# A change to a kernel

A Trainium2 kernel in Tile for eight cores. Each change is traced through the code before it is run; then its result is given, and at the end why.

## The inputs

From the reference program:

~~~python
kernel_name = 'mk_decoder_postln_d1_seqx_r4_881427'
~~~

The reference program's inputs, by name, type and shape, before any split over the cores:

~~~text
x: bfloat16 [16, 128, 256]
ctx_1024: bfloat16 [16, 128, 256]
L0_attn_Q_w: bfloat16 [16, 256, 64]
L0_attn_Q_b: bfloat16 [16, 64]
L0_attn_K_w: bfloat16 [16, 256, 64]
L0_attn_K_b: bfloat16 [16, 64]
L0_attn_V_w: bfloat16 [16, 256, 64]
L0_attn_V_b: bfloat16 [16, 64]
L0_attn_O_w: bfloat16 [16, 64, 256]
L0_attn_O_b: bfloat16 [256]
L0_xattn_Wq: bfloat16 [256, 1024]
L0_xattn_Wkv: bfloat16 [256, 2048]
L0_xattn_Wout: bfloat16 [1024, 256]
L0_xattn_bout: bfloat16 [256]
L0_ffn_gate_w: bfloat16 [8, 256]
L0_ffn_up_w: bfloat16 [8, 256, 256]
L0_ffn_up_b: bfloat16 [8, 256]
L0_ffn_down_w: bfloat16 [8, 256, 256]
L0_ffn_down_b: bfloat16 [8, 256]
L0_ffn_sh_up_w: bfloat16 [256, 256]
L0_ffn_sh_up_b: bfloat16 [256]
L0_ffn_sh_down_w: bfloat16 [256, 256]
L0_ffn_sh_down_b: bfloat16 [256]
~~~

## The kernel

This version passes the check below.

~~~python
from concourse import mybir, bass
from concourse.libnrt import CoreAddress, get_dma_mask_from_physical, logical_to_physical_core_id
F32 = mybir.dt.float32
BF = mybir.dt.bfloat16
AF = mybir.ActivationFunctionType
ALU = mybir.AluOpType
AX = mybir.AxisListType
SH = ("core_a", "core_b", "hbm")
B, S, D, H, DH, E = 2, 128, 256, 16, 64, 8
EPS = 1e-5
NEG = -1.0e5
DVE_MASK = ((0, 0, 0), (0, 0, 1), (0, 1, 0), (0, 1, 1), (1, 0, 0), (1, 0, 1), (1, 1, 0), (1, 1, 1),)
ON_ACT = """
qc02 qc01 qc00 kc00 qc12 qc10 qc11 qc13 kc11 kc10 ctc vc001 vc010 vc011 vc101 at01 xoc0 vc110 at10 xoc1 at11 xtc1
"""
ORDER = """
wu wu wu wu xtr0 xtr1 xc0 qbt xc1 Q0 qbc K0 qc03 qc02 qc01 qc00 Q1 kc01 kc00 S_00 qc12 K1 qc10 mx000 qc11 qc13 mx001
rt kc11 wvt N000 kc10 wvc N001 rtc T00 S_01 ex001 ctr mx010 wvm ex000 sl001 ctc mx011 sl000 N010 S_10 wmc N011 mx100
share T01 V00 ex010 mx101 ex011 V01 sl010 vc000 vc001 sl011 V10 vc010 vc011 A001 vc100 vc101 A011 A000 A010 rc001
rc011 oa0 rc000 nm001 N101 nm000 N100 T10 rc010 nm011 tr00 nm010 ex100 S_11 at00 ex101 tr01 sl100 mx111 o00 at01 sl101
xo0 mx110 o01 xoc0 N111 ls00 N110 A100 la00 A101 T11 rc100 lv00 rc101 nm100 V11 lp00 ex111 nm101 r0 ex110 tr10 sl111
vc111 vc110 ls01 at10 sl110 A111 xo1 la01 tsilu rc111 lv01 nm111 A110 lp01 oa1 rc110 o10 nm110 x2_0 xoc1 tr11 xt0 at11
y0 xtc0 g0 u04 gmx0 o11 gnh0 si08 gsel0 u02 gth0 ls10 gas0 d04 gd0 la10 si04 u00 gr0 lv10 ges0 lp10 si05 grd0 u01 gcb0
si00 r1 u03 si03 ls11 bc0 si02 la11 bt0 lv11 cbc0 lp11 si01 btc0 si07 x2_1 yb0 w02 si06 xt1 y1 w01 d02 xtc1 w00 w03 g1
d01 gmx1 gsel1 u11 gnh1 gth1 d03 gas1 gd1 si13 gr1 u13 ges1 si12 grd1 gcb1 u10 si16 bc1 si17 bt1 d00 si10 cbc1 u14
si11 btc1 u12 w11 si18 w13 yb1 d11 w10 si14 ls02 d13 si15 la02 d10 lv02 w12 tln lp02 d14 d12 f0 ls12 la12 ll12 le12 f1
"""
def input_shard_spec():
    return {"x": (SH, None, None), "ctx_1024": (SH, None, None), "L0_xattn_Wkv": (SH, None)}
def to_rank0(arm, rank):
    first = arm.logical - arm.logical % 8
    src, dst = (logical_to_physical_core_id(first + r, arm.node_id_4) for r in (rank, 0))
    to = CoreAddress.from_physical(dst)
    return to.pnc, to.rid, get_dma_mask_from_physical(src, dst)
def kernel(tc, ins, outs):
    nc = tc.nc
    out = outs[0]
    I = {k.replace("L0_", ""): v[tuple(slice(None) for _ in v.shape)] for k, v in ins.items()}
    with tc.sbuf_pool(name="w", bufs=1) as wp, tc.psum_pool(name="ps", bufs=6) as pp, tc.psum_pool(
        name="acc", bufs=1
    ) as ap, tc.sbuf_pool(name="work", bufs=2) as kp:
        def W(shape, name, dt=BF):
            return wp.tile(shape, dt, name=name)
        def PS(shape, dt=F32):
            return pp.tile(shape, dt, name="ps", tag="ps")
        warm = W([128, 512], "warm")
        nc.vector.memset(warm[:], 0.0)
        x_sb = W([S, B, D], "x_sb")
        nc.sync.dma_start(out=x_sb[:], in_=I["x"].rearrange("b t d -> t b d"))
        vbr = W([128, 512], "vbr")
        nc.vector.memset(vbr[:], 0.0)
        qkv = {n: W([128, 2, 4, 4, DH], "w" + n) for n in "QKV"}
        for half in range(2):
            for n in "QKV":
                src = I[f"attn_{n}_w"].rearrange("(g r h) (p j) d -> g r p h (j d)", g=2, r=2, j=4)
                for r, eng in ((0, nc.sync), (1, nc.scalar if half == 0 else nc.sync)):
                    eng.dma_start(
                        out=qkv[n][64 * r : 64 * r + 64, half].rearrange("p h j d -> p h (j d)"), in_=src[half, r]
                    )
        ident = W([128, 128], "ident")
        nc.gpsimd.memset(ident[:], 1.0)
        nc.gpsimd.affine_select(
            ident[:], ident[:], pattern=[[-1, 128]], compare_op=ALU.is_equal, fill=0.0, base=0, channel_multiplier=1
        )
        brow = W([8, 128], "brow")
        nc.gpsimd.dma_start(out=brow[:], in_=I["attn_Q_b"].rearrange("(c a) d -> c (a d)", a=2))
        for r in range(2):
            nc.gpsimd.dma_start(
                out=vbr[64 * r : 64 * r + 1].rearrange("p (g f) -> p g f", g=2),
                in_=I["attn_V_b"].rearrange("(g r h) d -> r g (h d)", g=2, r=2)[r : r + 1],
            )
        mask = W([128, 4, 128], "mask")
        nc.gpsimd.memset(mask[:], 0.0)
        nc.gpsimd.affine_select(
            mask[:], mask[:], pattern=[[0, 4], [-1, 128]], compare_op=ALU.is_ge, fill=NEG, base=0, channel_multiplier=1
        )
        ones = W([128, 128], "ones")
        nc.gpsimd.memset(ones[:], 1.0)
        nident = W([128, 128], "nident")
        nc.gpsimd.tensor_scalar(nident[:], ident[:], -1.0, None, op0=ALU.mult)
        vv = W([128, B, H, DH + 1], "vv")
        nc.gpsimd.memset(vv[:, :, :, DH : DH + 1], 1.0)
        epsb = W([128, 1], "epsb", F32)
        nc.gpsimd.memset(epsb[:], EPS)
        mhalf = W([128, 1], "mhalf", F32)
        nc.gpsimd.memset(mhalf[:], -0.5)
        nc.scalar.preload_act_table(AF.Exp)
        wv_sb = W([32, H * DH], "wv_sb")
        nc.sync.dma_start(out=wv_sb[:], in_=I["xattn_Wkv"][:, H * DH :])
        wxo = W([128, 8, D], "wxo")
        nc.sync.dma_start(out=wxo[:], in_=I["xattn_Wout"].rearrange("(c p) m -> p c m", p=128))
        ctx_sb = W([S, B, D], "ctx_sb")
        nc.sync.dma_start(out=ctx_sb[:], in_=I["ctx_1024"].rearrange("b t d -> t b d"))
        wo = W([128, 8, D], "wo")
        nc.sync.dma_start(out=wo[:], in_=I["attn_O_w"].rearrange("(c a) d m -> (a d) c m", a=2))
        up = W([128, 9, 2, D], "up")
        dn = W([128, 9, 2, D], "dn")
        for nm, t in (("up", up), ("down", dn)):
            nc.sync.dma_start(out=t[:, 8], in_=I[f"ffn_sh_{nm}_w"].rearrange("(p j) h -> p j h", j=2))
            for e in range(0, 8, 4):
                nc.sync.dma_start(
                    out=t[:, e : e + 4], in_=I[f"ffn_{nm}_w"][e : e + 4].rearrange("e (p j) h -> p e j h", j=2)
                )
        ob = W([1, D], "ob")
        nc.gpsimd.dma_start(out=ob[:], in_=I["attn_O_b"].rearrange("(o d) -> o d", o=1))
        bo = W([1, D], "bo")
        nc.gpsimd.dma_start(out=bo[:], in_=I["xattn_bout"].rearrange("(o d) -> o d", o=1))
        rows = W([17, D], "rows")
        nc.gpsimd.dma_start(out=rows[0:8, :], in_=I["ffn_up_b"][:, :])
        nc.gpsimd.dma_start(out=rows[8:9, :], in_=I["ffn_sh_up_b"].rearrange("(o d) -> o d", o=1))
        nc.gpsimd.dma_start(out=rows[9:17, :], in_=I["ffn_gate_w"][:, :])
        dnb = W([9, D], "dnb")
        nc.gpsimd.dma_start(out=dnb[0:8, :], in_=I["ffn_down_b"][:, :])
        nc.gpsimd.dma_start(out=dnb[8:9, :], in_=I["ffn_sh_down_b"].rearrange("(o d) -> o d", o=1))
        combT = W([9, B * S], "combT")
        nc.gpsimd.memset(combT[:], 1.0)
        ops = {}
        def op(*keys):
            def add(fn):
                for key in keys:
                    name = fn.__name__ + "".join(map(str, key))
                    ops[name] = lambda fn=fn, key=key: fn(*key)
                return fn
            return add
        BS = [(b,) for b in range(B)]
        GS = [(g,) for g in range(2)]
        UNITS = [(b, g) for b in range(B) for g in range(2)]
        HALVES = [(b, g, par) for b, g in UNITS for par in range(2)]
        ps = {}
        rr = [slice(0, 64), slice(64, 128)]
        def tok(b):
            return slice(b * S, (b + 1) * S)
        xT = W([128, 4, B * S], "xT")
        qb = W([128, 8], "qb", F32)
        qT = W([128, 8, B * S], "qT")
        kT = W([128, 8, B * S], "kT")
        attn = W([128, B, H * DH], "attn")
        attnT = W([128, B, 8, S], "attnT")
        def copy(name, dst, src):
            if name in ON_ACT.split():
                nc.scalar.activation(dst, src, AF.Identity)
            else:
                nc.vector.tensor_copy(dst, src)
        @op((0,), (1,))
        def xtr(h):
            ps["x", h] = PS([128, 2, B * S], BF)
            for j in range(2):
                for b in range(B):
                    for r in range(2):
                        nc.tensor.transpose(ps["x", h][rr[r], j, tok(b)], x_sb[:, b, 2 * h + j :: 4], ident[:])
        @op((0,), (1,))
        def xc(h):
            copy("xc%d" % h, xT[:, 2 * h : 2 * h + 2], ps["x", h][:])
        @op(())
        def qbt():
            ps["qb"] = PS([128, 8], BF)
            nc.tensor.transpose(ps["qb"][:], brow[:], ident[0:8, 0:8])
        @op(())
        def qbc():
            nc.vector.tensor_copy(qb[:], ps["qb"][:])
        def qk(n, g):
            p = ps[n, g] = [PS([128, 2, B * S]) for _ in range(2)]
            for j in range(4):
                for i in range(2):
                    for r in range(2):
                        for a in range(2):
                            nc.tensor.matmul(
                                p[r][rr[a], i, :], qkv[n][rr[r], g, 2 * i + a, j, :], xT[rr[r], j, :],
                                start=i == 0 and j == 0, stop=i == 1 and j == 3,
                            )
        @op(*GS)
        def Q(g):
            qk("Q", g)
        @op(*GS)
        def K(g):
            qk("K", g)
        @op(*[(g, i) for g in range(2) for i in range(4)])
        def qc(g, i):
            c = 4 * g + i
            src = ps["Q", g][i // 2][:, i % 2, :]
            if "qc%d%d" % (g, i) in ON_ACT.split():
                nc.scalar.activation(qT[:, c, :], src, AF.Identity, bias=qb[:, c : c + 1], scale=1.0)
            else:
                nc.vector.tensor_scalar(qT[:, c, :], src, qb[:, c : c + 1], None, op0=ALU.add)
        @op(*[(g, r) for g in range(2) for r in range(2)])
        def kc(g, r):
            c = 4 * g + 2 * r
            copy("kc%d%d" % (g, r), kT[:, c : c + 2, :], ps["K", g][r][:])
        @op(*UNITS)
        def V(b, g):
            p = ps["V", b, g] = [PS([128, 4, DH]) for _ in range(2)]
            for j in range(4):
                for r in range(2):
                    nc.tensor.matmul(
                        p[r][:], xT[rr[r], j, tok(b)], qkv["V"][rr[r], g, :, j, :], start=j == 0, stop=False
                    )
            for r in range(2):
                nc.tensor.matmul(
                    p[r][:].rearrange("p h d -> p (h d)"), ones[rr[r], :], vbr[rr[r], 256 * g : 256 * g + 256],
                    start=False, stop=True,
                )
        @op(*[(b, g, r) for b, g in UNITS for r in range(2)])
        def vc(b, g, r):
            h = 8 * g + 4 * r
            copy("vc%d%d%d" % (b, g, r), vv[:, b, h : h + 4, 0:DH], ps["V", b, g][r][:])
        @op(*HALVES)
        def M(b, g, par):
            p = ps["S", b, g, par] = PS([128, 4, 128])
            nc.tensor.matmul(p[:], ident[:], mask[:], start=True, stop=False)
        @op(*UNITS)
        def S_(b, g):
            for par in range(2):
                if (b, g, par) in DVE_MASK:
                    ps["S", b, g, par] = PS([128, 4, 128])
            for i in range(4):
                for par in range(2):
                    c = 4 * g + i
                    nc.tensor.matmul(
                        ps["S", b, g, par][:, i, :], qT[rr[par], c, tok(b)], kT[rr[par], c, tok(b)],
                        start=i == 0 and (b, g, par) in DVE_MASK, stop=i == 3,
                    )
        scr = W([128, 4, 128], "scr")
        @op(*HALVES)
        def mx(b, g, par):
            t = ps["mx", b, g, par] = kp.tile([128, 4], BF, name="mx", bufs=8)
            p = ps["S", b, g, par]
            if (b, g, par) not in DVE_MASK:
                nc.vector.tensor_reduce(t[:], p[:], axis=AX.X, op=ALU.max)
                return
            for i in range(4):
                nc.vector.tensor_tensor_reduce(
                    scr[:, i], p[:, i], mask[:, 0], 1.0, -3.0e38, ALU.add, ALU.max, t[:, i : i + 1]
                )
        @op(*HALVES)
        def N(b, g, par):
            t = ps["T", b, g, par] = PS([128, 4, 128])
            m = ps["mx", b, g, par]
            for i in range(4):
                nc.tensor.matmul(t[:, i, :], m[:, i : i + 1].broadcast_to([128, 128]), nident[:], start=i == 0, stop=False)
        @op(*UNITS)
        def T(b, g):
            for i in range(4):
                for par in range(2):
                    c = 4 * g + i
                    nc.tensor.matmul(
                        ps["T", b, g, par][:, i, :], kT[rr[par], c, tok(b)], qT[rr[par], c, tok(b)], start=False, stop=i == 3
                    )
        @op(*HALVES)
        def ex(b, g, par):
            p = ps["p", b, g, par] = kp.tile([128, 4, 128], BF, name="pe", bufs=8)
            nc.scalar.activation(p[:], ps["T", b, g, par][:], AF.Exp, scale=0.125)
        @op(*HALVES)
        def sl(b, g, par):
            p = ps["p", b, g, par]
            nc.gpsimd.affine_select(
                p[:], p[:], pattern=[[0, 4], [1, 128]], compare_op=ALU.is_ge, fill=0.0, base=0, channel_multiplier=-1
            )
        @op(*HALVES)
        def A(b, g, par):
            po = ps["A", b, g, par] = PS([128, 4, DH + 1])
            for i in range(4):
                nc.tensor.matmul(
                    po[:, i, :], ps["p", b, g, par][:, i, :], vv[:, b, 8 * g + 2 * i + par, :], start=i == 0, stop=i == 3
                )
        @op(*HALVES)
        def rc(b, g, par):
            t = ps["rc", b, g, par] = kp.tile([128, 4, 1], F32, name="rc", bufs=8)
            nc.vector.reciprocal(t[:], ps["A", b, g, par][:, :, DH : DH + 1])
        @op(*HALVES)
        def nm(b, g, par):
            po = ps["A", b, g, par]
            nc.vector.tensor_tensor(
                attn[:, b, 512 * g : 512 * g + 512].rearrange("p (i a d) -> p i a d", a=2, d=DH)[:, :, par, :],
                po[:, :, 0:DH], ps["rc", b, g, par][:].broadcast_to([128, 4, DH]), op=ALU.mult,
            )
        @op(*UNITS)
        def tr(b, g):
            pt = ps["at", b, g] = PS([128, 4, S], BF)
            for c in range(4):
                nc.tensor.transpose(pt[:, c, :], attn[:, b, (4 * g + c) * 128 : (4 * g + c + 1) * 128], ident[:])
        @op(*UNITS)
        def at(b, g):
            copy("at%d%d" % (b, g), attnT[:, b, 4 * g : 4 * g + 4], ps["at", b, g][:])
        wvT = W([128, 8, 32], "wvT")
        wm = W([32, D], "wm")
        wvo = W([128, 2, D], "wvo")
        cT = W([128, 2, B * S], "cT")
        @op(())
        def wvt():
            ps["wt"] = PS([128, 8, 32], BF)
            for c in range(8):
                nc.tensor.transpose(ps["wt"][:, c, :], wv_sb[:, c * 128 : (c + 1) * 128], ident[0:32, 0:32])
        @op(())
        def wvc():
            copy("wvc", wvT[:], ps["wt"][:])
        @op(())
        def wvm():
            p = ps["wm"] = PS([32, D])
            for c in range(8):
                nc.tensor.matmul(p[:], wvT[:, c, :], wxo[:, c, :], start=c == 0, stop=c == 7)
        @op(())
        def wmc():
            copy("wmc", wm[:], ps["wm"][:])
        @op(())
        def share():
            inc = cc.remote_dma_broadcast_einops(
                wvo[:], wm[:].rearrange_multi_partition("(p j) f -> p j f", j=2), remote_sem=cc.sems[B],
                repeat="R p j f -> S (R p) j f",
            )
            cc.wait_inc(cc.sems[B], inc, acquire=[wvo[:]])
        @op(())
        def ctr():
            pt = ps["c"] = PS([128, 2, B * S], BF)
            for j in range(2):
                for b in range(B):
                    nc.tensor.transpose(pt[:, j, tok(b)], ctx_sb[:, b, j::2], ident[:])
        @op(())
        def ctc():
            copy("ctc", cT[:], ps["c"][:])
        @op(*BS)
        def xo(b):
            p = ps["xo", b] = PS([128, D])
            nc.tensor.matmul(p[:], ones[0:1], bo[:], start=True, stop=False)
            for j in range(2):
                nc.tensor.matmul(p[:], cT[:, j, tok(b)], wvo[:, j, :], start=False, stop=j == 1)
        xos = W([128, B, D], "xos", F32)
        @op(*BS)
        def xoc(b):
            copy("xoc%d" % b, xos[:, b], ps["xo", b][:])
        x2 = W([128, B, D], "x2")
        x2T = W([128, 2, B * S], "x2T")
        @op(*BS)
        def oa(b):
            p = ps["o", b] = ap.tile([128, D], F32, name="acc", tag="acc%d" % b)
            nc.tensor.matmul(p[:], ident[:], x_sb[:, b], start=True, stop=False)
            nc.tensor.matmul(p[:], ones[0:1], ob[:], start=False, stop=False)
        @op(*UNITS)
        def o(b, g):
            for c in range(4 * g, 4 * g + 4):
                nc.tensor.matmul(ps["o", b][:], attnT[:, b, c, :], wo[:, c, :], start=False, stop=c == 7)
        LN = [(b, k) for b in range(B) for k in range(3)]
        r2 = {}
        def ln_src(b, k):
            return (ps["o", b] if k == 0 else r2[b] if k == 1 else ps["y", b])[:]
        @op(*LN)
        def ls(b, k):
            t = ps["st", b, k] = kp.tile([128, 6], F32, name="st", bufs=4)
            nc.vector.bn_stats(t[:], ln_src(b, k))
        @op(*LN)
        def la(b, k):
            t = ps["mv", b, k] = kp.tile([128, 2], F32, name="mv", bufs=4)
            nc.vector.bn_aggr(t[:], ps["st", b, k][:])
        @op(*LN)
        def lv(b, k):
            t = ps["ve", b, k] = kp.tile([128, 1], F32, name="ve", bufs=4)
            nc.vector.tensor_scalar(t[:], ps["mv", b, k][:, 1:2], EPS, None, op0=ALU.add)
        @op(*LN)
        def lp(b, k):
            t = ps["rs", b, k] = kp.tile([128, 1], F32, name="rs", bufs=4)
            nc.gpsimd.tensor_tensor(t[:], ps["ve", b, k][:], mhalf[:], op=ALU.pow)
        @op((1, 2))
        def ll(b, k):
            t = ps["lg"] = kp.tile([128, 1], F32, name="lg")
            nc.scalar.activation(t[:], ps["mv", b, k][:, 1:2], AF.Ln, bias=epsb[:], scale=1.0)
        @op((1, 2))
        def le(b, k):
            t = ps["rs", b, k] = kp.tile([128, 1], F32, name="rs", bufs=4)
            nc.scalar.activation(t[:], ps["lg"][:], AF.Exp, scale=-0.5)
        @op(*BS)
        def r(b):
            r2[b] = kp.tile([128, D], F32, name="r2")
            nc.vector.scalar_tensor_tensor(
                r2[b][:], ps["o", b][:], ps["rs", b, 0][:], xos[:, b], op0=ALU.mult, op1=ALU.add
            )
        @op(*BS)
        def x2_(b):
            nc.vector.tensor_scalar(
                x2[:, b], r2[b][:], ps["mv", b, 1][:, 0:1], ps["rs", b, 1][:], op0=ALU.subtract, op1=ALU.mult
            )
        @op(*BS)
        def xt(b):
            pt = ps["x2T", b] = PS([128, 2, S], BF)
            for j in range(2):
                nc.tensor.transpose(pt[:, j, :], x2[:, b, j::2], ident[:])
        @op(*BS)
        def xtc(b):
            copy("xtc%d" % b, x2T[:, :, tok(b)], ps["x2T", b][:])
        ub = W([128, 2, 9], "ub", F32)
        gT = W([128, 2, 8], "gT")
        comb = W([128, B, E], "comb")
        @op(())
        def rt():
            pt = ps["rows"] = PS([128, 2, 18], BF)
            for j in range(2):
                nc.tensor.transpose(pt[:, j, 0:17], rows[:, j::2], ident[0:17, 0:17])
        @op(())
        def rtc():
            nc.vector.tensor_copy(ub[:], ps["rows"][:, :, 0:9])
            nc.vector.tensor_copy(gT[:], ps["rows"][:, :, 9:17])
        def small(name, b, w=E):
            t = ps[name, b] = kp.tile([128, w], F32, name=name)
            return t[:]
        @op(*BS)
        def g(b):
            pg = ps["g", b] = PS([128, E])
            for j in range(2):
                nc.tensor.matmul(pg[:], x2T[:, j, tok(b)], gT[:, j, :], start=j == 0, stop=j == 1)
        @op(*BS)
        def gmx(b):
            nc.vector.max(small("top", b), ps["g", b][:])
        @op(*BS)
        def gnh(b):
            nc.vector.tensor_scalar(small("nh", b, 1), ps["top", b][:, 0:1], -0.5, None, op0=ALU.mult)
        @op(*BS)
        def gth(b):
            nc.scalar.activation(small("th", b), ps["g", b][:], AF.Tanh, bias=ps["nh", b][:], scale=0.5)
        @op(*BS)
        def gsel(b):
            nc.vector.tensor_scalar(
                small("sel", b), ps["g", b][:], ps["top", b][:, 1:2], 1e-20, op0=ALU.is_ge, op1=ALU.add
            )
        @op(*BS)
        def gd(b):
            nc.vector.tensor_scalar(small("dn1", b), ps["th", b][:], -1.0, 1.0, op0=ALU.mult, op1=ALU.add)
        @op(*BS)
        def gr(b):
            nc.vector.reciprocal(ps["dn1", b][:], ps["dn1", b][:])
        @op(*BS)
        def gas(b):
            nc.vector.scalar_tensor_tensor(
                small("as", b), ps["th", b][:], 1.0, ps["sel", b][:], op0=ALU.add, op1=ALU.mult
            )
        @op(*BS)
        def ges(b):
            dd = small("dd", b, 1)
            nc.vector.scalar_tensor_tensor(
                small("es", b), ps["as", b][:], 1.0, ps["dn1", b][:], op0=ALU.mult, op1=ALU.mult, accum_out=dd
            )
        @op(*BS)
        def grd(b):
            nc.vector.reciprocal(small("rd", b, 1), ps["dd", b][:])
        @op(*BS)
        def gcb(b):
            nc.vector.tensor_scalar(comb[:, b], ps["es", b][:], ps["rd", b][:], None, op0=ALU.mult)
        cb = W([128, B, E, S], "cb")
        hT = W([128, B, 9, 2, S], "hT")
        hs = W([128, B, 8, 2, S], "hs")
        PAIRS = [(b, k) for b in range(B) for k in range(5)]
        def pair(k):
            return range(2 * k, min(2 * k + 2, 9))
        @op(*BS)
        def bc(b):
            p = ps["cb", b] = PS([128, E, S], BF)
            for e in range(E):
                nc.tensor.transpose(p[:, e, :], comb[:, b, e : e + 1].broadcast_to([128, 128]), ident[:])
        @op(*BS)
        def cbc(b):
            copy("cbc%d" % b, cb[:, b], ps["cb", b][:])
        @op(*BS)
        def bt(b):
            ps["ct", b] = PS([8, S], BF)
            nc.tensor.transpose(ps["ct", b][:], comb[:, b], ident[:])
        @op(*BS)
        def btc(b):
            nc.vector.tensor_copy(combT[0:8, tok(b)], ps["ct", b][:])
        @op(*PAIRS)
        def u(b, k):
            p = ps["u", b, k] = PS([128, 2, 2, S])
            for i, e in enumerate(pair(k)):
                for jj in range(2):
                    for j in range(2):
                        nc.tensor.matmul(
                            p[:, i, jj, :], up[:, e, j, jj::2], x2T[:, j, tok(b)], start=j == 0, stop=j == 1
                        )
        @op(*[(b, e) for b in range(B) for e in range(9)])
        def si(b, e):
            for jj in range(2):
                nc.scalar.activation(
                    hT[:, b, e, jj, :], ps["u", b, e // 2][:, e % 2, jj, :], AF.Silu, bias=ub[:, jj, e : e + 1], scale=1.0
                )
        @op(*[(b, k) for b, k in PAIRS if k < 4])
        def w(b, k):
            es = slice(2 * k, 2 * k + 2)
            nc.vector.tensor_tensor(
                hs[:, b, es], hT[:, b, es],
                cb[:, b, es].rearrange("p e (o t) -> p e o t", o=1).broadcast_to([128, 2, 2, S]), op=ALU.mult,
            )
        LAST_DOWN = {b: [n for n in ORDER.split() if n.startswith("d%d" % b)][-1] for b in range(B)}
        @op(*BS)
        def y(b):
            p = ps["y", b] = ap.tile([128, D], F32, name="acc", tag="acc%d" % b)
            nc.tensor.matmul(p[:], ident[:], x2[:, b], start=True, stop=False)
        @op(*PAIRS)
        def d(b, k):
            last = LAST_DOWN[b] == "d%d%d" % (b, k)
            for e in pair(k):
                src = hT if e == 8 else hs
                for jj in range(2):
                    nc.tensor.matmul(
                        ps["y", b][:], src[:, b, e, jj, :], dn[:, e, jj, :], start=False,
                        stop=last and e == pair(k)[-1] and jj == 1,
                    )
        @op(*BS)
        def yb(b):
            nc.tensor.matmul(ps["y", b][:], combT[:, tok(b)], dnb[:], start=False, stop=False)
        fin = W([128, B, D], "fin")
        every = W([128, B, 8, D], "every")
        @op(*BS)
        def f(b):
            nc.vector.tensor_scalar(
                fin[:, b], ps["y", b][:], ps["mv", b, 2][:, 0:1], ps["rs", b, 2][:], op0=ALU.subtract, op1=ALU.mult
            )
        @op(())
        def tsilu():
            nc.scalar.preload_act_table(AF.Silu)
        @op(())
        def tln():
            nc.scalar.preload_act_table_set("natural_log_exp_and_others")
        @op(())
        def wu():
            nc.tensor.matmul(PS([128, 512])[:], warm[:, 0:128], warm[:], start=True, stop=True)
        et = mybir.EngineType
        with tc.collective(replica_groups=[list(range(8))], shared_outs=[wvo[:], every[:]], sems=B + 1) as cc:
            with tc.manual_schedule(engines={et.Activation, et.DVE, et.PE, et.Pool}):
                for name in ORDER.split():
                    ops[name]()
            oview = out.rearrange("(r b) t d -> b t r d", b=B)
            for arm in tc.SwitchCoreId([et.Pool, et.SP], n=128):
                rank = arm.logical % 8
                pnc, rid, mask = to_rank0(arm, rank)
                arrivals = sum(bin(to_rank0(arm, q)[2]).count("1") for q in range(1, 8))
                if rank == 0:
                    cc.wait_entry_barrier(synchronizes=[every[:]])
                for b in range(B):
                    if rank == 0:
                        nc.sync.dma_start(out=oview[b, :, 0], in_=fin[:, b])
                        cc.wait_inc(cc.sems[b], arrivals, acquire=[every[:, b, 1:8]])
                        nc.sync.dma_start(out=oview[b, :, 1:8], in_=every[:, b, 1:8])
                    else:
                        cc.remote_dma(
                            every[:, b, rank], fin[:, b], remote_sem=cc.sems[b], pid=pnc, routing_id=rid, dma_engine_mask=mask
                        )
~~~

## The check

Each version is built for the chip and then run in the instruction-level simulator with its race detector on. The run must end, and the outputs must be finite and agree with the reference within bounds. A version can fail by a data race, a semaphore race, a deadlock, NaN or inf, wrong values, a read of memory that it has not written, or a refusal by the build. The simulator fills memory that was never written with NaN and refuses most reads of bytes that still belong to an earlier tile. Tile gives a tile its slot at its first write; tiles of one tag take their slots in the order in which the code first writes them, while other ready work may be reordered; a deadlock over slots is found when the kernel is built.

## Change 1, to the kernel above

~~~diff
--- before.py
+++ after.py
@@ -11,19 +11,19 @@
 NEG = -1.0e5
 DVE_MASK = ((0, 0, 0), (0, 0, 1), (0, 1, 0), (0, 1, 1), (1, 0, 0), (1, 0, 1), (1, 1, 0), (1, 1, 1),)
 ON_ACT = """
-qc02 qc01 qc00 kc00 qc12 qc10 qc11 qc13 kc11 kc10 ctc vc001 vc010 vc011 vc101 at01 xoc0 vc110 at10 xoc1 at11 xtc1
+qc03 qc00 kc00 qc10 qc12 qc13 kc11 vc011 wvc wtc ctc vc000 wmc vc100 vc101 at01 vc110 vc111 xoc0 at10 xoc1 cbc0 xtc1
 """
 ORDER = """
-wu wu wu wu xtr0 xtr1 xc0 qbt xc1 Q0 qbc K0 qc03 qc02 qc01 qc00 Q1 kc01 kc00 S_00 qc12 K1 qc10 mx000 qc11 qc13 mx001
-rt kc11 wvt N000 kc10 wvc N001 rtc T00 S_01 ex001 ctr mx010 wvm ex000 sl001 ctc mx011 sl000 N010 S_10 wmc N011 mx100
-share T01 V00 ex010 mx101 ex011 V01 sl010 vc000 vc001 sl011 V10 vc010 vc011 A001 vc100 vc101 A011 A000 A010 rc001
-rc011 oa0 rc000 nm001 N101 nm000 N100 T10 rc010 nm011 tr00 nm010 ex100 S_11 at00 ex101 tr01 sl100 mx111 o00 at01 sl101
-xo0 mx110 o01 xoc0 N111 ls00 N110 A100 la00 A101 T11 rc100 lv00 rc101 nm100 V11 lp00 ex111 nm101 r0 ex110 tr10 sl111
-vc111 vc110 ls01 at10 sl110 A111 xo1 la01 tsilu rc111 lv01 nm111 A110 lp01 oa1 rc110 o10 nm110 x2_0 xoc1 tr11 xt0 at11
-y0 xtc0 g0 u04 gmx0 o11 gnh0 si08 gsel0 u02 gth0 ls10 gas0 d04 gd0 la10 si04 u00 gr0 lv10 ges0 lp10 si05 grd0 u01 gcb0
-si00 r1 u03 si03 ls11 bc0 si02 la11 bt0 lv11 cbc0 lp11 si01 btc0 si07 x2_1 yb0 w02 si06 xt1 y1 w01 d02 xtc1 w00 w03 g1
-d01 gmx1 gsel1 u11 gnh1 gth1 d03 gas1 gd1 si13 gr1 u13 ges1 si12 grd1 gcb1 u10 si16 bc1 si17 bt1 d00 si10 cbc1 u14
-si11 btc1 u12 w11 si18 w13 yb1 d11 w10 si14 ls02 d13 si15 la02 d10 lv02 w12 tln lp02 d14 d12 f0 ls12 la12 ll12 le12 f1
+wu wu wu wu xtr1 xtr0 xc1 xc0 qbt Q0 qbc K0 qc01 qc03 qc00 qc02 Q1 kc01 kc00 S_00 qc11 qc10 K1 qc12 mx000 qc13 mx001
+V01 kc11 kc10 wvt vc011 rt wvc rtc vc010 S_01 wvm mx010 ctr wtc V00 mx011 ctc wmt vc000 vc001 T00 wmc share T01 ex001
+S_10 ex000 sl001 mx100 ex011 V10 sl000 ex010 mx101 sl011 vc100 A001 vc101 A000 sl010 rc001 A011 rc000 T10 nm001 rc011
+nm000 A010 nm011 ex100 oa0 tr00 rc010 ex101 S_11 nm010 sl100 at00 tr01 mx111 sl101 A100 V11 at01 rc100 mx110 o00 vc110
+vc111 o01 nm100 xo0 ls00 A101 T11 xoc0 la00 rc101 lv00 nm101 lp00 ex111 tr10 r0 ex110 sl111 ls01 at10 sl110 la01 A111
+tsilu xo1 lv01 rc111 lp01 nm111 A110 oa1 o10 rc110 x2_0 xoc1 nm110 y0 xt0 tr11 xtc0 at11 g0 u01 gmx0 gnh0 o11 gsel0
+gth0 si03 gd0 gas0 u04 gr0 ls10 si02 u02 ges0 la10 grd0 si08 u00 lv10 gcb0 lp10 si04 bt0 bc0 btc0 r1 si01 d04 yb0 ls11
+cbc0 u03 la11 lv11 lp11 si05 w01 si00 x2_1 d01 w02 si07 xt1 w00 y1 d02 xtc1 si06 g1 u10 gmx1 gnh1 gsel1 d00 gth1 w03
+si11 gd1 gas1 u13 gr1 si10 ges1 grd1 u11 gcb1 si17 bc1 si16 d03 si13 cbc1 bt1 u14 si12 btc1 u12 w10 si18 ls02 yb1 d10
+w13 si14 la02 w11 d14 si15 d13 lv02 lp02 w12 tln d11 f0 d12 ls12 la12 ll12 le12 f1
 """
 def input_shard_spec():
     return {"x": (SH, None, None), "ctx_1024": (SH, None, None), "L0_xattn_Wkv": (SH, None)}
@@ -101,8 +101,8 @@
                 nc.sync.dma_start(
                     out=t[:, e : e + 4], in_=I[f"ffn_{nm}_w"][e : e + 4].rearrange("e (p j) h -> p e j h", j=2)
                 )
-        ob = W([1, D], "ob")
-        nc.gpsimd.dma_start(out=ob[:], in_=I["attn_O_b"].rearrange("(o d) -> o d", o=1))
+        ob = W([128, D], "ob")
+        nc.gpsimd.dma_start(out=ob[:], in_=I["attn_O_b"].partition_broadcast(128))
         bo = W([1, D], "bo")
         nc.gpsimd.dma_start(out=bo[:], in_=I["xattn_bout"].rearrange("(o d) -> o d", o=1))
         rows = W([17, D], "rows")
@@ -114,6 +114,10 @@
         nc.gpsimd.dma_start(out=dnb[8:9, :], in_=I["ffn_sh_down_b"].rearrange("(o d) -> o d", o=1))
         combT = W([9, B * S], "combT")
         nc.gpsimd.memset(combT[:], 1.0)
+        xob = W([S, B, D], "xob")
+        nc.gpsimd.tensor_tensor(
+            xob[:], x_sb[:], ob[:].rearrange("p (o d) -> p o d", o=1).broadcast_to([128, B, D]), op=ALU.add
+        )
         ops = {}
         def op(*keys):
             def add(fn):
@@ -231,19 +235,24 @@
                 nc.vector.tensor_tensor_reduce(
                     scr[:, i], p[:, i], mask[:, 0], 1.0, -3.0e38, ALU.add, ALU.max, t[:, i : i + 1]
                 )
-        @op(*HALVES)
-        def N(b, g, par):
-            t = ps["T", b, g, par] = PS([128, 4, 128])
-            m = ps["mx", b, g, par]
-            for i in range(4):
-                nc.tensor.matmul(t[:, i, :], m[:, i : i + 1].broadcast_to([128, 128]), nident[:], start=i == 0, stop=False)
         @op(*UNITS)
         def T(b, g):
+            t = [PS([128, 4, 128]) for _ in range(2)]
+            for par in range(2):
+                ps["T", b, g, par] = t[par]
+            for i in range(4):
+                for swap in range(2):
+                    for r in range(2):
+                        par = r ^ swap
+                        nc.tensor.matmul(
+                            t[par][:, i, rr[r]], ps["mx", b, g, par][rr[r], i : i + 1].broadcast_to([64, 128]),
+                            nident[rr[r], rr[r]], start=i == 0 and swap == 0, stop=False,
+                        )
             for i in range(4):
                 for par in range(2):
                     c = 4 * g + i
                     nc.tensor.matmul(
-                        ps["T", b, g, par][:, i, :], kT[rr[par], c, tok(b)], qT[rr[par], c, tok(b)], start=False, stop=i == 3
+                        t[par][:, i, :], kT[rr[par], c, tok(b)], qT[rr[par], c, tok(b)], start=False, stop=i == 3
                     )
         @op(*HALVES)
         def ex(b, g, par):
@@ -282,6 +291,7 @@
         def at(b, g):
             copy("at%d%d" % (b, g), attnT[:, b, 4 * g : 4 * g + 4], ps["at", b, g][:])
         wvT = W([128, 8, 32], "wvT")
+        wmT = W([128, 2, 32], "wmT")
         wm = W([32, D], "wm")
         wvo = W([128, 2, D], "wvo")
         cT = W([128, 2, B * S], "cT")
@@ -295,9 +305,21 @@
             copy("wvc", wvT[:], ps["wt"][:])
         @op(())
         def wvm():
-            p = ps["wm"] = PS([32, D])
-            for c in range(8):
-                nc.tensor.matmul(p[:], wvT[:, c, :], wxo[:, c, :], start=c == 0, stop=c == 7)
+            p = ps["wmT"] = PS([128, 2, 32])
+            for j in range(2):
+                for c in range(8):
+                    nc.tensor.matmul(
+                        p[:, j, :], wxo[:, c, 128 * j : 128 * j + 128], wvT[:, c, :],
+                        start=j == 0 and c == 0, stop=j == 1 and c == 7,
+                    )
+        @op(())
+        def wtc():
+            copy("wtc", wmT[:], ps["wmT"][:])
+        @op(())
+        def wmt():
+            ps["wm"] = PS([32, D], BF)
+            for j in range(2):
+                nc.tensor.transpose(ps["wm"][:, 128 * j : 128 * j + 128], wmT[:, j, :], ident[:])
         @op(())
         def wmc():
             copy("wmc", wm[:], ps["wm"][:])
@@ -332,8 +354,7 @@
         @op(*BS)
         def oa(b):
             p = ps["o", b] = ap.tile([128, D], F32, name="acc", tag="acc%d" % b)
-            nc.tensor.matmul(p[:], ident[:], x_sb[:, b], start=True, stop=False)
-            nc.tensor.matmul(p[:], ones[0:1], ob[:], start=False, stop=False)
+            nc.tensor.matmul(p[:], ident[:], xob[:, b], start=True, stop=False)
         @op(*UNITS)
         def o(b, g):
             for c in range(4 * g, 4 * g + 4):
~~~

### Trace

1. The hunks in order.
- ON_ACT and ORDER: N ops are gone, `wtc` and `wmt` are added, and most ops move.
- `ob` becomes [128, D], filled by a `partition_broadcast(128)` DMA.
- `xob` [S, B, D] is new, a Pool add of `x_sb` and `ob`.
- N is folded into `T`: two PS tiles, four K=64 matmuls per i, then the old kT/qT matmuls.
- `wmT` [128, 2, 32] is new. `wvm` now makes the transposed product, `wtc` copies it, and `wmt` transposes it back into a BF PS tile.
- `oa`: one matmul from `xob` replaces two.

2. ORDER, operands before use. `S_00` follows qc01 qc03 qc00 qc02 and kc01 kc00. `S_01` follows qc11 qc10 qc12 qc13 and kc11 kc10. `T00` follows mx000 and mx001; `T01` follows mx010 and mx011; `T10` follows mx100 and mx101; `T11` follows mx111 and mx110. `A001` follows vc000 and vc001, and `A111` follows vc110 and vc111. `o11` follows `at11`, and `ls10` follows `o11`. For b=0 the downs run d04 d01 d02 d00 d03, so LAST_DOWN is d03, before `ls02`. For b=1 the last is d12, and each d1k follows its w1k or si18. Each read has its writer earlier.

3. Could the tag "ps" (6 slots) deadlock? Live tiles counted along ORDER:
- Start: Q0 with K0 and qb peaks at 5, then 4 after `qbc`. At `S_00` the count is 4 (K0 was drained, Q1 holds 2). At `K1` it is 5, because qc11 and qc10 freed one. At `V01` it is 4.
- Middle: `T00` makes 3 (one S_01 or ctr tile having drained), `T01` 4, `S_10` 5 after ex001. `V10` makes 4 and `T10` 5 (A001, A000, A011 plus two).
- Later: `V11` makes 5 (S_11's even half, tr01, A100 plus two). `T11` makes 4. The expert section has g0, u01, u04 and later bt0 and bc0, at most 4.
The count never passes 6, and every drain that is needed stands earlier. acc0 and acc1 are reused by `y0` after `r0` and by `y1` after `r1`. No slot cycle appears.

4. `ob` and `xob`. The DMA writes all 128 rows of `ob`; Pool reads `x_sb`, `ob`, both SBUF, and writes `xob` in full: [128, 2, 256]. `oa(b)` reads `xob[:, b]` after it, with Tile's dependency. The sum rounds to bf16 once, an error of the size of bf16 input rounding. Legal and written before read.

5. `wvm`. Output `p[:, j, :]` is [128, 32], lhsT `wxo[:, c, 128j:128j+128]` is [128, 128] and rhs `wvT[:, c, :]` is [128, 32]. `start` is true only at j=0, c=0, which clears the bank's bits. At j=1, c=0 the columns 32..63 have clear bits, so they are overwritten, as the PSUM page of the Trainium skill describes. `wmt` transposes [128, 32] to [32, 128] twice into a BF tile, with matching dtypes. `wmc` reads [32, D] before `share`. This closes.

6. The new bias in `T`, values. With r=0 the output columns 0..63 get −mx[k] for k in 0..63; with r=1 columns 64..127 get the other half. The dropped off-diagonal blocks of `nident` are zero, so the sum equals the old N. Bits: for i=0, swap=0 r=0 starts bank p0, and r=1 starts bank p1. With swap=1 the other halves land on clear bits and overwrite. For i=1..3 the columns are new and also overwrite. The kT/qT matmuls then add. In order, the numbers are right.

7. The same matmuls, order and banks. Are two row tiles ever neighbours in one bank? `par = r ^ swap` runs for each i:
- swap 0: (rows 0–63, bank p0), (rows 64–127, bank p1)
- swap 1: (rows 0–63, bank p1), (rows 64–127, bank p0)
The second and third write bank p1 from rows 64–127 and then rows 0–63. Both outputs span all 128 partitions, so all four quadrants are shared; only the columns differ (64..127 and 0..63). The fourth of i=0 writes p0 from rows 64–127, and the first of i=1 writes p0 from rows 0–63. The last of i=3 is (rows 64–127, p0), and the first kT matmul is (rows 0–63, p0). At i=3 r=1 of the bias and i=0 par=0 of kT thus meet again.

8. Does something order those pairs? They are both TensorE matmuls, and Tile puts no semaphore between two of those. The TensorE page of the Trainium skill has matmuls in disjoint row groups start about 4 ns apart and run concurrently, so issue order is not separation in time. The PSUM page says that different row tiles may not access one bank at the same time, that software must keep them apart, and that disjoint columns still collide. The third matmul waits for rows 0–63 to finish the first, which started before the second, so the streams overlap at the tail rather than fully. That narrows the overlap but is no ordering between the second and the third.

9. Compare the other row-tiled ops. `qk` writes `p[r]`, `V` writes `p[r]` (with its bias split over `ones[rr[r], :]` and `vbr[rr[r], ...]`), and `S_` and the kT part write the bank of `par`, which is also the row half. Each bank there has one row tile. The removed `N` used K=128, covering both row halves and so conflicting with each later row tile in the array. The new loop is the first place where both row halves write one bank.

10. Weighing. Order, slots, shapes, bits and values close. What stays open is the cross-row-tile writing in `T`, present in all four units and on every schedule, since the PE order is fixed. The `swap` pairing separates only the matmuls of a pair, not the boundaries between pairs. The forecast is a PSUM bank conflict between two TensorE writes that nothing orders; the doubt is whether the detector counts such a tail overlap.

Verdict before the run: it fails with a data race (chance of passing: 36 in 100).

### Result

The version failed with a data race.

~~~text
concourse.bass_interp.WorkerRaceCondition: Worker process crashed during simulation: 1 (exit code 1), 2 (exit code 1), 3 (exit code 1), 4 (exit code 1), 5 (exit code 1), 6 (exit code 1), 7 (exit code 1), 8 (exit code 1)
Worker 1 raised bass_rust.PsumBankConflict: PSUM bank conflict (core 0): PE WRITE(ps_499) and the earlier PE WRITE(ps_499) both use PSUM bank 2, partitions 0-31, and nothing orders them: the earlier instruction is PE instruction #438 and engine PE is only synchronized with PE instructions through #410. PSUM collision: two Tensor Engine matmuls from different row tiles (stationary operands at SBUF partitions 64 and 0, tiling mode 64x128) write the same PSUM bank quadrant (partitions 0-127 and 0-127) without ordering. The PE array runs different row tiles of one tiling mode concurrently; on trn2 [cut]
Prior Instruction I-501 :  PE Matmult wait:S[DVE_88]>=25 out=[dt.float32@ps_499_set+64:[[512, 128], [1, 64]]] in=[dt.bfloat16@nident_141_set+8256:[[128, 64], [1, 64]], dt.bfloat16@mx_401_set+256:[[4, 64], [0, 128]]] start_tensor_calc=True stop_tensor_calc=False tile_size=(64, 128) tile_position=(64, 0) ldweights=False  layer=timed_kernel
Current Instruction I-502 :  PE Matmult out=[dt.float32@ps_499_set:[[512, 128], [1, 64]]] in=[dt.bfloat16@nident_141_set:[[128, 64], [1, 64]], dt.bfloat16@mx_401_set:[[4, 64], [0, 128]]] start_tensor_calc=False stop_tensor_calc=False tile_size=(64, 128) tile_position=(0, 0) ldweights=False  layer=timed_kernel
Prior Instruction Traceback:
File "kernel.py", line 547, in kernel
ops[name]()
File "kernel.py", line 126, in <lambda>
ops[name] = lambda fn=fn, key=key: fn(*key)
File "kernel.py", line 247, in T
nc.tensor.matmul(
~~~

## Trying a fix

Step 7 found it: its second and third matmuls are I-501 (position (64, 0), start True, columns from 64) and I-502 (position (0, 0)), both into ps_499, bank 2. Each bias block needs one K=128 product, since its bank needs maxima from both row halves.

~~~diff
--- before.py
+++ after.py
@@ -242,11 +242,9 @@
                 ps["T", b, g, par] = t[par]
             for i in range(4):
-                for swap in range(2):
-                    for r in range(2):
-                        par = r ^ swap
-                        nc.tensor.matmul(
-                            t[par][:, i, rr[r]], ps["mx", b, g, par][rr[r], i : i + 1].broadcast_to([64, 128]),
-                            nident[rr[r], rr[r]], start=i == 0 and swap == 0, stop=False,
-                        )
+                for par in range(2):
+                    nc.tensor.matmul(
+                        t[par][:, i, :], ps["mx", b, g, par][:, i : i + 1].broadcast_to([128, 128]),
+                        nident[:], start=i == 0, stop=False,
+                    )
             for i in range(4):
                 for par in range(2):
~~~

The bias now uses all 128 rows, so only the kT/qT matmuls are row-tiled in T, one half per bank. The passing kernel already ran N100 and then T10 into one bank this way. First writes still take t[0] before t[1], so slots keep their order. What may still show is a fault behind the first: the new schedule, xob rounding or the wmT path. Chance of passing: 88 in 100.

The patched version passed the check.

The run confirms that the patched bias, the new ORDER, `xob` and the `wmT` path pass together; the patched version was not run on a chip. The patch cures the fault and keeps the bias folded into `T`, giving up only its row split. The cause's "needs one K=128 product" is too strong: a real ordering between the two row tiles would also satisfy the rule.

## Why change 1 failed

The rule is in the PSUM page of the Trainium skill: different row tiles of one tiling mode may not write one bank quadrant without ordering. Before the change `N` wrote each bank with all 128 rows, a different tiling mode, and the kT/qT matmuls then used one row half per bank. A chip is at risk too: that page measured error 1004 at four or more fp32 columns, and these writes have 64 (this kernel not run there).

The trace in hindsight. The forecast was right. Steps 7 and 8 decided it.
Step 3 is false in "Q0 with K0 and qb peaks at 5": `qbc` stands before `K0`, so the count is 3 after `Q0` and 4 at `K0`; 5 is first reached at `K1`. It is also false in "one S_01 or ctr tile having drained": before `T00` both S_01 tiles and the ctr tile are drained, and the third tile is `wmt`'s. The limit of 6 still holds, and the patched version, with the same ORDER, passed.
The doubt in step 10, whether the detector counts the overlap, is settled: it reports the pair because nothing orders the two writes, whatever their overlap.

To carry over. Where matmuls use row tiles, as when a K=128 matmul is split into two row halves, list for each PSUM bank quadrant which row tiles write it; two row tiles of one tiling mode in one bank quadrant can collide even at disjoint columns unless something orders them.
